# A change to a kernel

A Trainium2 kernel in raw Bass. Each change is traced through the code before it is run; then its result is given, and at the end why.

## The inputs

From the reference program:

~~~python
kernel_name = 'mk_seq_preln_d1_jaxref_r8_5d24b1'
~~~

The reference program's inputs, by name, type and shape:

~~~text
L0_attn_hidden_states: float32 [2, 1024, 128]
L0_attn_queries: float32 [128, 128]
L0_ffn_ln1_w: float32 [128]
L0_ffn_ln2_w: float32 [128]
L0_ffn_wqkv: float32 [192, 128]
L0_ffn_wo: float32 [128, 128]
L0_ffn_gate_w: float32 [8, 128]
L0_ffn_w13: float32 [8, 512, 128]
L0_ffn_w2: float32 [8, 128, 256]
~~~

## The kernel

This version passes the check below. Parts that the changes do not touch are left out, as marked.

~~~python
import concourse.bass as bass
from concourse import mybir
from contextlib import ExitStack
P = 128
B, S, HID = 2, 1024, 128
NH, NKV, HD = 16, 4, 8
REP = NH // NKV
E, FFN = 8, 256
EPS = 1e-5
T = S // P
C2 = 512
NC_ = S // C2
TC = C2 // P
NG = B * NKV
QK0, RQ0, K0, RK0, V0 = 0, 128, 256, 288, 320
WQK = 352
# ... lines 17 to 25 left out
STREAM = [("s", u) for u in S_UNITS]
# ... lines 27 to 84 left out
def build_program(nc, x_in, queries, ln1, ln2, wqk, wo_t, gate_t, w13_t, w2_t,
                  cos_q, sin_q, cos_k, sin_k, out):
    F, FR, BF = mybir.dt.float32, mybir.dt.float32r, mybir.dt.bfloat16
    ALU, ACT, AX = mybir.AluOpType, mybir.ActivationFunctionType, mybir.AxisListType
    ctx = ExitStack()
    with ctx:
        def sb(name, shape, dt=F, scope=ctx):
# ... lines 92 to 99 stand in the diff
        y = sb("y", [P, B * T, HID])
        otok = sb("otok", [P, T, NG, 32])
        w13h, w13l = sb("w13h", [P, E, 2 * FFN], FR), sb("w13l", [P, E, 2 * FFN], FR)
        w2h, w2l = sb("w2h", [P, E, 2, HID], FR), sb("w2l", [P, E, 2, HID], FR)
        qmat = sb("qmat", [P, HID])
        ln1c, ln2c = sb("ln1c", [P, 1]), sb("ln2c", [P, 1])
        wqk_sb = sb("wqk_sb", [P, WQK])
        wo_sb = sb("wo_sb", [P, HID])
        gate_sb = sb("gate_sb", [P, E])
        ident = sb("ident", [P, P])
# ... lines 110 to 119 stand in the diff
        mx2 = sb("mx2", [P, TC, REP])
        neg = sb("neg", [P, NC_, REP, 2, TC])
        m_rows = [sb(f"m_rows{c}", [32, P]) for c in range(NC_)]
        o_sb = [sb(f"o_sb{c}", [P, C2]) for c in range(NC_)]
        o_rec = [sb(f"o_rec{c}", [P, TC, REP]) for c in range(NC_)]
        s_ab = ExitStack()
# ... lines 126 to 147 stand in the diff
        s_c = ExitStack()
        h2h, h2l = sb("h2h", [P, B * S], FR, s_c), sb("h2l", [P, B * S], FR, s_c)
        ot = [sb(f"ot{b}", [P, S], F, s_c) for b in range(B)]
        h2 = sb("h2", [P, B * T, HID], F, s_c)
        h2t = sb("h2t", [P, B * S], F, s_c)
# ... lines 153 to 165 left out
        bank = [ctx.enter_context(nc.psum_tensor(f"bank{i}", [P, C2], F)) for i in range(2)]
        pair = [ctx.enter_context(nc.psum_tensor(f"pair{i}", [P, 2, C2], F)) for i in range(2)]
        obank = [ctx.enter_context(nc.psum_tensor(f"obank{i}", [P, C2], F)) for i in range(2)]
        BK = [bank[0][:, :], bank[1][:, :], pair[0][:, 0, :], pair[0][:, 1, :],
              pair[1][:, 0, :], pair[1][:, 1, :], obank[0][:, :], obank[1][:, :]]
        ld_x = [sem(f"ld_x{b}") for b in range(B)]
        ld_w = sem("ld_w")
        ld_rope = sem("ld_rope")
        ld_moe = sem("ld_moe")
# ... lines 175 to 181 stand in the diff
        a_tr = sem("a_tr")
        a_ht = sem("a_ht")
# ... lines 184 to 196 stand in the diff
        s_ready, s_free = sem("s_ready"), sem("s_free")
        m_neg = sem("m_neg")
        n_hi, n_mx = sem("n_hi"), sem("n_mx")
        n_rc = sem("n_rc")
        ld_m = [[sem(f"ld_m{c}{i}") for i in range(2)] for c in range(NC_)]
# ... lines 202 to 208 left out
        c_var, c_rms = sem("c_var"), sem("c_rms")
# ... lines 210 to 220 left out
        d_o, d_tr = sem("d_o"), sem("d_tr")
        d_acc = sem("d_acc")
        st = sem("st")
# ... lines 224 to 233 stand in the diff
        @block.sync
        def _(sp):
            sp.dma_start(x[:, 0:T, :], x_v[0]).then_inc(ld_x[0], 16)
            for dst, src in ((qmat[:, :], queries), (ln1c[:, :], ln1), (ln2c[:, :], ln2),
                             (wqk_sb[:, :], wqk), (wo_sb[:, :], wo_t), (gate_sb[:, :], gate_t)):
                sp.dma_start(dst, src).then_inc(ld_w, 16)
            sp.dma_start(x[:, T:2 * T, :], x_v[1]).then_inc(ld_x[1], 16)
            for dst, src in ((cq, cos_q), (sq, sin_q), (ck, cos_k), (sk, sin_k)):
                sp.dma_start(dst[:, :], src).then_inc(ld_rope, 16)
# ... lines 243 to 283 stand in the diff
                sp.wait_ge(s_free, idx(n, T0) + 1 if c == 0 else idx(n + 1, T1) + 1)
                for r in range(REP):
                    j = r % 2
                    sp.dma_start(
                        tq_stk[par][r // 2][64 * j + 32:64 * j + 34, C2 * c:C2 * (c + 1)].bitcast(F)
                        .rearrange("p (i n) -> p i n", i=TC),
                        m_rows[c][8 * r:8 * (r + 1), :]).then_inc(ld_m[c][par], 16)
            def period(n, par, s_next=True, t_next=True, m_next=True):
                load_m(n, 1, par)
                if s_next:
                    sp.wait_ge(s_ready, idx(n, NE - 1) + 1)
                    load_s(n + 2, par)
                if t_next:
                    sp.wait_ge(pv_done, NS * n)
# ... lines 298 to 307 stand in the diff
                period(1 + 2 * it, 1)
                period(2 + 2 * it, 0)
            period(5, 1)
            period(6, 0, s_next=False)
            period(7, 1, s_next=False, t_next=False, m_next=False)
            def gate_store(b):
                sp.wait_ge(c_gc, 2 * (b + 1))
                sp.dma_start(g_scr[:, S * b:S * (b + 1)], gate_wt[b][:, :]).then_inc(gw_st, 16)
                sp.wait_ge(gw_st, 16 * (b + 1))
            def chunk(ch, first=False):
                for e in range(E):
                    if not (first and e < 4):
                        sp.wait_ge(d_sw, 2 * E * ch + 2 * (e - 4) + 2)
                    sp.dma_start(wbc[e % 4][:, :], g_scr[e:e + 1, bass.ds(C2 * ch, C2)]
                                 .broadcast_to([P, C2])).then_inc(ld_b[e % 4], 16)
                    if e == 5 and not first:
                        result(ch - 1)
            def result(ch):
                sp.wait_ge(d_acc, ch + 1)
                sp.dma_start(out_v[bass.ds(TC * ch, TC), :, :].rearrange("t p d -> p t d"),
                             x[:, bass.ds(TC * ch, TC), :]).then_inc(st, 16)
            gate_store(0)
            sp.wait_ge(pv_done, NS * NG)
# ... lines 331 to 335 left out
            result(B * NC_ - 1)
            sp.wait_ge(st, 16 * B * NC_)
        @block.gpsimd
        def _(pool):
            pool.memset(ident[:, :], 0.0).then_inc(cst, 1)
# ... lines 341 to 351 stand in the diff
                                   base=0, pattern=[[-1, P]], channel_multiplier=1).then_inc(cst, 1)
            pool.affine_select(out=mask_bf[:, :], in_=mask_bf[:, :], compare_op=ALU.is_ge, fill=MASKED,
# ... lines 354 to 361 stand in the diff
            for i in range(2):
                pool.wait_ge(w_hi, 2 + i)
# ... lines 364 to 376 stand in the diff
                        continue
                    for t in range(2):
                        v = 2 * s + t
# ... lines 380 to 383 left out
                        pool.tensor_tensor(tick[:, 1:2], tick[:, 0:1], tick[:, 0:1], ALU.mult)
                        pool.affine_select(out=blk, in_=blk, compare_op=ALU.is_ge, fill=0.0, base=0,
                                           pattern=[[0, 2], [1, P]], channel_multiplier=-1).then_inc(k_done, 1)
                        if last and v == 2 * C_AT["dve0"][1] + 1:
                            c_root(0)
# ... lines 389 to 395 stand in the diff
            period(NG - 1, last=True)
            def chunk(ch, first=False):
                for m in range(2 * E):
# ... lines 399 to 401 left out
                    pool.tensor_tensor(gl[m % 4][:, :], gg[m % 2][:, :], gh[m % 4][:, :].bitcast(F),
                                       ALU.subtract).then_inc(d_lo, 1)
                    if first and m == C_AT["dve1"][1]:
                        c_root(1)
            chunk(0, first=True)
            with pool.Fori(1, B * NC_) as ch:
# ... lines 408 to 457 stand in the diff
                    act.wait_ge(s_ready, idx(n, O0) + 1 if c == 0 else idx(n + 1, O1) + 1)
                act.copy(o_sb[c][:, :], o_acc[:, :]).then_inc(o_cp, 1)
            def c_ot(b, X):
                for c in range(NC_):
                    act.wait_ge(c_tr, 4 * b + c + 1)
                    act.copy(ot[b][:, C2 * c:C2 * (c + 1)], X[c]).then_inc(c_cp, 1)
            def c_h2t(b, X):
                for c in range(NC_):
                    cs = slice(S * b + C2 * c, S * b + C2 * (c + 1))
                    act.wait_ge(c_tr, 4 * b + 2 + c + 1)
                    act.activation(h2t[:, cs], X[c], ACT.Copy, scale=ln2c[:, 0:1]).then_inc(c_cp, 1)
                    act.activation(h2h[:, cs], X[c], ACT.Copy, scale=ln2c[:, 0:1]).then_inc(c_hi, 1)
# ... lines 470 to 491 left out
            def finish():
                act.copy(out_t[:, :], obank[0][:, :]).then_inc(d_o, 1)
            def hi_part(ch, m, first):
# ... lines 495 to 497 left out
                act.copy(gh[m % 4][:, :], gg[m % 2][:, :]).then_inc(d_hi, 1)
# ... lines 499 to 515 left out
            act.wait_ge(d_dn, 2 * E * B * NC_)
            finish()
        @block.vector
        def _(dve):
            steps = [0]
            def link(ins):
                steps[0] += 1
                ins.then_inc(vq, 1)
                dve.wait_ge(vq, steps[0])
            def variance(b):
                for i in range(T * b, T * (b + 1)):
                    last = dve.bn_stats(stats[:, i, :], x[:, i, :])
                link(last)
# ... lines 529 to 599 stand in the diff
                dve.wait_ge(n_hi, 2 * n + c + 1)
                dve.scalar_tensor_tensor(neg[:, c, :, 1, :].bitcast(FR), src, -1.0, neg[:, c, :, 0, :],
                                         ALU.mult, ALU.subtract).then_inc(m_neg, 1)
            def element(n, half, par, e, no, bk):
                kind, u = STREAM[e]
                dve.wait_ge(s_ready, no + 1)
                src = S_BANKS[bk]
                if kind == "s":
                    i, k0, nb, heads = u
                    w = nb * P
                    dst = mx[:, i // TC, i % TC, heads[0]:heads[-1] + 1] if k0 == 0 \
                        else mx2[:, i - TC, heads[0]:heads[-1] + 1]
                    dve.reduce_max(dst, src[:, 0:w * len(heads)].rearrange("p (h k) -> p h k", h=len(heads)),
                                   AX.X).then_inc(s_free, 1)
# ... lines 614 to 627 left out
            def rows(n, half, par, c, src):
                if not (isinstance(n, int) and n == 0):
                    dve.wait_ge(ld_m[c][1 - par], 64 * (half + par))
                dve.tensor_copy(m_rows[c][:, :], src[0:32, 0:P]).then_inc(s_free, 1)
            def o_norm(n, c, bk):
                src = bk.rearrange("p (i h d) -> p i h d", i=TC, h=REP)
                dve.reciprocal(o_rec[c][:, :, :], src[:, :, :, HD]).then_inc(n_rc, 1)
                dve.wait_ge(n_rc, 2 * n + c + 1)
                dst = otok[:, TC * c:TC * (c + 1), bass.ds(n, 1), :].rearrange("p i g (h d) -> p (i g) h d", h=REP)
                dve.tensor_tensor(dst, src[:, :, :, 0:HD],
                                  o_rec[c][:, :, :].unsqueeze(3).broadcast_to([P, TC, REP, HD]),
                                  ALU.mult).then_inc(s_free, 1)
# ... lines 640 to 650 left out
            def c_stats(b, X):
# ... lines 652 to 659 left out
                dve.scalar_tensor_tensor(r, mv2[:, :, 1], EPS, r, ALU.add, ALU.add).then_inc(c_var, 1)
# ... lines 661 to 671 left out
            def c_shift(b, X):
                dve.wait_ge(c_lg, b + 1)
                src = X[0][:, 0:T * E].rearrange("p (t e) -> p t e", t=T)
# ... lines 675 to 677 left out
            def c_top2(b, X):
# ... lines 679 to 690 left out
                dve.tensor_tensor(gate_w[:, bt[b], :], ex[:, :, :],
                                  r8[:, 1, :].unsqueeze(2).broadcast_to([P, T, E]), ALU.mult).then_inc(c_w, 1)
            def c_gate_rows(b, X):
                for c in range(NC_):
                    dve.wait_ge(c_gt, 2 * b + c + 1)
                    dve.tensor_copy(gate_wt[b][:, C2 * c:C2 * (c + 1)], X[c][0:E, :]).then_inc(c_gc, 1)
# ... lines 697 to 715 left out
            def sum_up(ch):
                dve.wait_ge(d_tr, ch + 1)
                xs = x[:, bass.ds(TC * ch, TC), :].rearrange("p t d -> p (t d)")
                dve.tensor_tensor(xs, xs, obank[1][:, :], ALU.add).then_inc(d_acc, 1)
            def chunk(ch, first=False):
                for m in range(2 * E):
# ... lines 722 to 725 left out
                    dve.tensor_tensor(sw[m % 2][:, :], silu[m % 2][:, :], wbc[e % 4][:, :],
                                      ALU.mult).then_inc(d_sw, 1)
# ... lines 728 to 731 left out
                    dve.tensor_tensor(gg[m % 2][:, :], sw[m % 2][:, :], pair[m % 2][:, 0, :],
                                      ALU.mult).then_inc(d_g, 1)
# ... lines 734 to 737 left out
                    if first:
                        for i, f in enumerate(C_STEPS):
# ... lines 740 to 742 left out
            with dve.Fori(1, B * NC_) as ch:
                chunk(ch)
# ... lines 745 to 804 stand in the diff
                if isinstance(n, int) and n >= NG:
                    pe.wait_ge(s_free, no)
                elif not (isinstance(no, int) and no < NSB):
                    pe.wait_ge(s_free, no - NSB + 1)
                if kind == "s":
# ... lines 810 to 816 stand in the diff
                    last = pe.matmul(o, sq_stk[par][:, P * i:P * (i + 1)],
                                     sk_stk[par][:, heads[0]:heads[0] + nh, P * k0:P * k0 + w],
                                     start=True, stop=not diag)
                    if diag:
                        last = pe.matmul(o[:, :, w - P:w], ident_bf[:, :],
                                         mask_bf[:, :].unsqueeze(1).broadcast_to([P, nh, P]),
                                         start=False, stop=True)
                    last.then_inc(s_ready, 1)
                elif kind == "t":
                    g, c = (n, 0) if e == T0 else (n - 1, 1)
                    pe.wait_ge(m_neg, 2 * g + c + 1)
                    pe.transpose(bk[0:32, 0:P], neg[:, c, :, :, :].rearrange("p h s i -> p (h s i)"),
                                 ident[:, :]).then_inc(s_ready, 1)
# ... lines 830 to 847 left out
            def c_attn(b, X):
                pe.wait_ge(s_free, TAIL if b == 0 else len(_ORDER))
                if b == 1:
                    pe.wait_ge(e_done, NU * NG)
                for c in range(NC_):
                    for i in range(TC):
                        src = otok[:, TC * c + i, NKV * b:NKV * (b + 1), :].rearrange("p g d -> p (g d)")
# ... lines 855 to 886 left out
            def period(n, half, par, first=False, last=False):
                for item in ITEMS:
                    kind, s = item[0], item[1]
# ... lines 890 to 892 left out
                    elif kind == "st":
# ... lines 894 to 896 left out
                        if s == 0 and t == 0:
                            pe.wait_ge(ld_t[par], 16 * 7 * (half + 1))
                        if j == 0 and t == 0:
                            pe.wait_ge(ld_m[c][par], 64 * (half + 1))
# ... lines 901 to 912 left out
                    elif kind == "pv":
                        if s >= LAG:
                            if s - LAG == 0 and not first:
                                pe.wait_ge(o_cp, 2 * n)
                            if s - LAG == TC:
                                pe.wait_ge(o_cp, 2 * n + 1)
                            times_v(n, par, s - LAG)
                        elif not first:
                            times_v(n - 1, 1 - par, NS - LAG + s)
# ... lines 922 to 928 stand in the diff
                period(2 + 2 * it, it + 1, 0)
            period(NG - 1, 3, 1, last=True)
            for s in range(NS - LAG, NS):
                times_v(NG - 1, 1, s)
            pe.wait_ge(w_lo, 3)
            pe.wait_ge(c_lo, 1)
            pe.wait_ge(o_cp, 2 * NG)
# ... lines 936 to 950 left out
            def chunk(ch, first=False):
                for m in range(2 * E):
                    for which, bk, free, ready in ((0, bank[m % 2][:, :], d_s, d_a),
# ... lines 954 to 960 left out
                        last.then_inc(ready, 1)
# ... lines 962 to 985 left out
def _rope_tables():
# ... lines 987 to 990 left out
    cos, sin = np.cos(ang).astype(np.float32), np.sin(ang).astype(np.float32)
    sin = sin * np.where(np.arange(HD) < HD // 2, -1.0, 1.0).astype(np.float32)[:, None]
    scale = np.float32(HD ** -0.5)
    cq, sq = np.tile(cos * scale, (NH, 1)), np.tile(sin * scale, (NH, 1))
# ... lines 995 to 998 left out
def kernel(**inputs):
# ... lines 1000 to 1003 left out
    turned = (np.arange(HD) + HD // 2) % HD
# ... lines 1005 to 1024 left out
    args = [nc.dram_tensor(k, v.shape, mybir.dt.from_np(v.dtype), kind="ExternalInput").ap()
            for k, v in arrays.items()]
    args.append(nc.dram_tensor("result", (B, S, HID), mybir.dt.float32, kind="ExternalOutput").ap())
# ... lines 1028 to 1030 left out
~~~

## The check

Each version is built for the chip and then run in the instruction-level simulator with its race detector on. The run must end, and the outputs must be finite and agree with the reference within bounds. A version can fail by a data race, a semaphore race, a deadlock, NaN or inf, wrong values, a read of memory that it has not written, or a refusal by the build. The simulator fills memory that was never written with NaN and refuses most reads of bytes that still belong to an earlier tile.

## Change 1, to the kernel above

~~~diff
--- before.py
+++ after.py
@@ -92,8 +92,8 @@
             return scope.enter_context(nc.sbuf_tensor(name, shape, dt))
         def sem(name):
             return ctx.enter_context(nc.semaphore(name))
-        q_scr = nc.dram_tensor("q_scr", [NG, P, S], F, kind="Internal").ap()
-        k_scr = nc.dram_tensor("k_scr", [NG, 32, S], F, kind="Internal").ap()
+        q_scr = nc.dram_tensor("q_scr", [4, NG * REP * HD, S], F, kind="Internal").ap()
+        k_scr = nc.dram_tensor("k_scr", [4, NG * HD, S], F, kind="Internal").ap()
         g_scr = nc.dram_tensor("g_scr", [E, B * S], F, kind="Internal").ap()
         v_scr = nc.dram_tensor("v_scr", [NG, P, T * 32], F, kind="Internal").ap()
         x = sb("x", [P, B * T, HID])
@@ -110,10 +110,11 @@
         ident_bf, mask_bf = sb("ident_bf", [P, P], BF), sb("mask_bf", [P, P], BF)
         tick = sb("tick", [P, 2])
         tri = sb("tri", [P, E, E])
-        eps_c, m_half = sb("eps_c", [P, 1]), sb("m_half", [P, T])
+        m_half = sb("m_half", [P, 2, T])
         stats = sb("stats", [P, B * T, 6])
         mv = sb("mv", [P, B * T, 2])
-        var_t, rstd = sb("var_t", [P, B * T]), sb("rstd", [P, B * T])
+        var_t = sb("var_t", [P, B, 2, T])
+        rstd = sb("rstd", [P, B, 2, T])
         rms = sb("rms", [P, B * T])
         gate_w = sb("gate_w", [P, B * T, E])
         mx = sb("mx", [P, NC_, TC, REP])
@@ -126,22 +127,31 @@
         w13r, w2r = sb("w13r", [P, E, 2 * FFN], F, s_ab), sb("w2r", [P, E, 2, HID], F, s_ab)
         sk_stk = [sb(f"sk_stk{i}", [P, REP, S], FR, s_ab) for i in range(2)]
         s_a = ExitStack()
-        h_a = [sb(f"h_a{b}", [P, T, HID], F, s_a) for b in range(B)]
-        ht_a = [sb(f"ht_a{b}", [P, S], F, s_a) for b in range(B)]
-        g_sb = [sb(f"g_sb{b}", [P, HID], F, s_a) for b in range(B)]
-        m_sb = [sb(f"m_sb{b}", [P, HID], F, s_a) for b in range(B)]
-        cq, sq = sb("cq", [P, S], F, s_a), sb("sq", [P, S], F, s_a)
-        ck, sk = sb("ck", [64, C2], F, s_a), sb("sk", [64, C2], F, s_a)
-        t_cos, t_sin = sb("t_cos", [P, C2], F, s_a), sb("t_sin", [P, C2], F, s_a)
-        q_hi, q_lo = sb("q_hi", [P, S], FR, s_a), sb("q_lo", [P, S], FR, s_a)
-        k_hi, k_lo = sb("k_hi", [64, C2], FR, s_a), sb("k_lo", [64, C2], FR, s_a)
-        vaug = sb("vaug", [P, NKV, T, 32], F, s_a)
+        h_a, ht_a, g_sb, m_sb, q_hi, q_lo, k_hi, k_lo, vaug = [], [], [], [], [], [], [], [], []
+        for b in range(B):
+            h_a.append(sb(f"h_a{b}", [P, T, HID], F, s_a))
+            ht_a.append(sb(f"ht_a{b}", [P, S], F, s_a))
+            g_sb.append(sb(f"g_sb{b}", [P, HID], F, s_a))
+            m_sb.append(sb(f"m_sb{b}", [P, HID], F, s_a))
+            q_hi.append(sb(f"q_hi{b}", [P, S], FR, s_a))
+            q_lo.append(sb(f"q_lo{b}", [P, S], FR, s_a))
+            k_hi.append(sb(f"k_hi{b}", [64, C2], FR, s_a))
+            k_lo.append(sb(f"k_lo{b}", [64, C2], FR, s_a))
+            if b == 0:
+                cq, sq = sb("cq", [P, S], F, s_a), sb("sq", [P, S], F, s_a)
+                ck, sk = sb("ck", [64, C2], F, s_a), sb("sk", [64, C2], F, s_a)
+                t_cos = [sb(f"t_cos{i}", [P, C2], F, s_a) for i in range(2)]
+                t_sin = sb("t_sin", [P, C2], F, s_a)
+                vaug.append(sb("vaug0", [P, NKV, T, 32], F, s_a))
+        vaug.append(sb("vaug1", [P, NKV, T, 32], F, s_a))
         s_a.close()
         s_b = ExitStack()
         sq_stk = [sb(f"sq_stk{i}", [P, S], FR, s_b) for i in range(2)]
-        tq_stk = [[sb(f"tq_stk{i}{t}", [P, S], FR, s_b) for t in range(2)] for i in range(2)]
-        tk_stk = [sb(f"tk_stk{i}", [P, S], FR, s_b) for i in range(2)]
-        v_stk = [sb(f"v_stk{i}", [P, T, 32], F, s_b) for i in range(2)]
+        tq_stk, tk_stk, v_stk = [], [], []
+        for i in range(2):
+            tq_stk.append([sb(f"tq_stk{i}{t}", [P, S], FR, s_b) for t in range(2)])
+            tk_stk.append(sb(f"tk_stk{i}", [P, S], FR, s_b))
+            v_stk.append(sb(f"v_stk{i}", [P, T, 32], F, s_b))
         pt = sb("pt", [P, NPB, 2, C2], F, s_b)
         s_b.close()
         s_ab.close()
@@ -175,7 +185,6 @@
         cst = sem("cst")
         zeroed = sem("zeroed")
         vq = sem("vq")
-        aq = sem("aq")
         a_var = sem("a_var")
         a_std = sem("a_std")
         a_h = sem("a_h")
@@ -184,13 +193,13 @@
         a_g, a_gs = sem("a_g"), sem("a_gs")
         a_m, a_ms = sem("a_m"), sem("a_ms")
         a_att, a_x1 = sem("a_att"), sem("a_x1")
-        a_qk = sem("a_qk")
-        a_rope = sem("a_rope")
+        a_qk = [sem(f"a_qk{b}") for b in range(B)]
         a_v, a_vs = sem("a_v"), sem("a_vs")
+        a_mul = sem("a_mul")
         a_sum = sem("a_sum")
         a_hi = sem("a_hi")
         a_lo = sem("a_lo")
-        scr = sem("scr")
+        scr = [sem(f"scr{b}") for b in range(B)]
         w_hi, w_lo = sem("w_hi"), sem("w_lo")
         ld_s = [sem(f"ld_s{i}") for i in range(2)]
         ld_t = [sem(f"ld_t{i}") for i in range(2)]
@@ -224,10 +233,10 @@
         block = ctx.enter_context(nc.Block())
         out_v = out.rearrange("b (t p) d -> (b t) p d", p=P)
         x_v = x_in.rearrange("b (t p) d -> b p t d", p=P)
+        SCR_DONE = 16 * (2 * NC_ + 2 * NC_ + 1)
         S_BANKS = [BK[0], BK[1], BK[7]]
         o_acc = obank[0]
-        def tr_bank(b, k, c):
-            return BK[4 * b + (1 if k < 4 else 2) + c]
+        XA = [(BK[0], BK[1], BK[6], BK[7]), (BK[2], BK[3], BK[4], BK[5])]
         BANKS_C = [(BK[0], BK[1]), (BK[3], BK[5])]
         C_AT = {"act": (3, 11, 15, 4, 9, 12), "dve0": (2, 3, 4, 6, 7, 8, 10), "dve1": (5, 6, 7, 10, 11, 12, 15),
                 "pe0": (1, 2, 5, 6, 9), "pe1": (3, 5, 9, 10, 14)}
@@ -243,41 +252,44 @@
             sp.dma_start(w13r[:, :, :], w13_t.rearrange("e h f -> h e f")).then_inc(ld_moe, 16)
             sp.dma_start(w2r[:, :, :, :],
                          w2_t.rearrange("e (t p) h -> p e t h", p=P)).then_inc(ld_moe, 16)
-            for b in range(B):
+            def write_scratch(b):
                 sp.wait_ge(a_hi, 3 * b + 1)
                 sp.wait_ge(a_lo, 3 * b + 1)
-                for part, slots in ((k_hi, (0, 2)), (k_lo, (1, 3))):
-                    for s in slots:
-                        for c in range(NC_):
-                            sp.dma_start(
-                                k_scr[NKV * b:NKV * (b + 1), HD * s:HD * (s + 1), C2 * c:C2 * (c + 1)],
-                                part[32 * c:32 * (c + 1), :].bitcast(F)).then_inc(scr, 16)
+                rows_ = NKV * HD
+                kv = k_scr.rearrange("(s r) m n -> m s r n", r=2)[rows_ * b:rows_ * (b + 1)]
+                for r, part in enumerate((k_hi[b], k_lo[b])):
+                    for c in range(NC_):
+                        sp.dma_start(kv[:, :, r, C2 * c:C2 * (c + 1)],
+                                     part[32 * c:32 * (c + 1), :].bitcast(F).unsqueeze(1)
+                                     .broadcast_to([32, 2, C2])).then_inc(scr[b], 16)
+                qv = q_scr.rearrange("(s r) m n -> m s r n", r=2)[P * b:P * (b + 1)]
                 for c in range(NC_):
                     sp.wait_ge(a_hi, 3 * b + 2 + c)
                     sp.wait_ge(a_lo, 3 * b + 2 + c)
-                    qv = q_scr[NKV * b:NKV * (b + 1)].rearrange("g (h s d) n -> (g h) s d n", h=REP, s=4)
-                    for part, slots in ((q_hi, (0, 1)), (q_lo, (2, 3))):
-                        for s in slots:
-                            sp.dma_start(qv[:, s, :, C2 * c:C2 * (c + 1)],
-                                         part[:, C2 * c:C2 * (c + 1)].bitcast(F)).then_inc(scr, 16)
+                    for s, part in enumerate((q_hi[b], q_lo[b])):
+                        sp.dma_start(qv[:, s, :, C2 * c:C2 * (c + 1)],
+                                     part[:, C2 * c:C2 * (c + 1)].bitcast(F).unsqueeze(1)
+                                     .broadcast_to([P, 2, C2])).then_inc(scr[b], 16)
                 sp.wait_ge(a_vs, b + 1)
                 sp.dma_start(v_scr[NKV * b:NKV * (b + 1)].rearrange("g p n -> p g n"),
-                             vaug[:, :, :, :].rearrange("p g t n -> p g (t n)")).then_inc(scr, 16)
-                sp.wait_ge(scr, 16 * 17 * (b + 1))
+                             vaug[b][:, :, :, :].rearrange("p g t n -> p g (t n)")).then_inc(scr[b], 16)
+            def q_rows(n, r):
+                return q_scr[:, bass.ds(REP * HD * n + HD * r, HD), :]
+            def k_rows(n):
+                return k_scr[:, bass.ds(HD * n, HD), :]
             def load_s(n, par):
-                sp.dma_start(sq_stk[par][:, :].bitcast(F), q_scr[bass.ds(n, 1), :, :]).then_inc(ld_s[par], 16)
                 for r in range(REP):
-                    sp.dma_start(sk_stk[par][32 * r:32 * (r + 1), r, :].bitcast(F),
-                                 k_scr[bass.ds(n, 1), :, :]).then_inc(ld_s[par], 16)
+                    sp.dma_start(sq_stk[par][32 * r:32 * (r + 1), :].bitcast(F), q_rows(n, r)).then_inc(ld_s[par], 16)
+                    sp.dma_start(sk_stk[par][32 * r:32 * (r + 1), r, :].bitcast(F), k_rows(n)).then_inc(ld_s[par], 16)
             def load_t(n, par):
                 for t in range(2):
                     for j in range(2):
                         r = 2 * t + j
                         sp.dma_start(tq_stk[par][t][64 * j:64 * j + 32, :].bitcast(F),
-                                     q_scr[bass.ds(n, 1), 32 * r:32 * (r + 1), :]).then_inc(ld_t[par], 16)
+                                     q_rows(n, r)).then_inc(ld_t[par], 16)
                 for j in range(2):
                     sp.dma_start(tk_stk[par][64 * j:64 * j + 32, :].bitcast(F),
-                                 k_scr[bass.ds(n, 1), :, :]).then_inc(ld_t[par], 16)
+                                 k_rows(n)).then_inc(ld_t[par], 16)
                 sp.dma_start(v_stk[par][:, :, :].rearrange("p t n -> p (t n)"),
                              v_scr[bass.ds(n, 1), :, :]).then_inc(ld_t[par], 16)
             def load_m(n, c, par):
@@ -298,10 +310,15 @@
                     load_t(n + 1, 1 - par)
                 if m_next:
                     load_m(n + 1, 0, 1 - par)
+            write_scratch(0)
             sp.wait_ge(zeroed, 2)
-            for par in range(2):
-                load_s(par, par)
-                load_t(par, par)
+            sp.wait_ge(scr[0], SCR_DONE)
+            load_s(0, 0)
+            load_t(0, 0)
+            load_s(1, 1)
+            write_scratch(1)
+            sp.wait_ge(scr[1], SCR_DONE)
+            load_t(1, 1)
             load_m(0, 0, 0)
             period(0, 0, t_next=False)
             with sp.Fori(0, 2) as it:
@@ -341,11 +358,8 @@
             pool.memset(ident_bf[:, :], 0.0).then_inc(cst, 1)
             pool.memset(mask_bf[:, :], 0.0).then_inc(cst, 1)
             pool.memset(tri[:, :, :], 1.0).then_inc(cst, 1)
-            pool.memset(eps_c[:, :], EPS).then_inc(cst, 1)
             pool.memset(tick[:, :], 0.0).then_inc(cst, 1)
-            pool.memset(m_half[:, :], -0.5)
-            for i in range(2):
-                pool.memset(sk_stk[i][:, :, :].bitcast(F), 0.0).then_inc(zeroed, 1)
+            pool.memset(m_half[:, :, :], -0.5).then_inc(cst, 1)
             pool.wait_ge(cst, 6)
             for m in (ident, ident_bf):
                 pool.affine_select(out=m[:, :], in_=m[:, :], compare_op=ALU.not_equal, fill=1.0,
@@ -354,8 +368,26 @@
                                base=0, pattern=[[-1, P]], channel_multiplier=1).then_inc(cst, 1)
             pool.affine_select(out=tri[:, :, :], in_=tri[:, :, :], compare_op=ALU.is_gt, fill=0.0,
                                base=0, pattern=[[1, E], [-1, E]], channel_multiplier=0).then_inc(cst, 1)
-            pool.memset(vaug[:, :, :, HD:HD + 1], 1.0).then_inc(cst, 1)
-            pool.memset(vaug[:, :, :, HD + 1:32], 0.0).then_inc(cst, 1)
+            for b in range(B):
+                pool.memset(vaug[b][:, :, :, HD:HD + 1], 1.0).then_inc(cst, 1)
+                pool.memset(vaug[b][:, :, :, HD + 1:32], 0.0).then_inc(cst, 1)
+            def power(b, n):
+                pool.wait_ge(a_var, n)
+                pool.tensor_tensor(rstd[:, b, :, :], var_t[:, b, :, :], m_half[:, :, :],
+                                   ALU.pow).then_inc(a_std, 1)
+            def zero(i):
+                pool.memset(sk_stk[i][:, :, :].bitcast(F), 0.0).then_inc(zeroed, 1)
+            power(0, 1)
+            power(1, 2)
+            zero(0)
+            power(0, 3)
+            power(1, 4)
+            zero(1)
+            for i in range(2):
+                pool.wait_ge(scr[i], SCR_DONE)
+                for j in range(2):
+                    pool.wait_ge(cst, 14 + 2 * i + j)
+                    pool.memset(tk_stk[i][64 * j + 32:64 * j + 34, :].bitcast(F), 1.0).then_inc(cst, 1)
             pool.wait_ge(w_hi, 1)
             pool.tensor_tensor(w2l[:, :, :, :], w2r[:, :, :, :], w2h[:, :, :, :].bitcast(F),
                                ALU.subtract).then_inc(w_lo, 1)
@@ -364,13 +396,6 @@
                 e0, e1 = i * E // 2, (i + 1) * E // 2
                 pool.tensor_tensor(w13l[:, e0:e1, :], w13r[:, e0:e1, :],
                                    w13h[:, e0:e1, :].bitcast(F), ALU.subtract).then_inc(w_lo, 1)
-            pool.wait_ge(scr, 16 * 17 * B)
-            pool.wait_ge(w_lo, 3)
-            for i in range(2):
-                for j in range(2):
-                    pool.wait_ge(cst, 12 + 2 * i + j)
-                    pool.memset(tk_stk[i][64 * j + 32:64 * j + 34, :].bitcast(F), 1.0).then_inc(cst, 1)
-            pool.wait_ge(cst, 16)
             def period(n, last=False):
                 for s, (c, j) in enumerate(SLOTS):
                     if not DIAG[s]:
@@ -389,7 +414,7 @@
             def c_root(b):
                 pool.wait_ge(c_var, b + 1)
                 r = rms[:, T * b:T * (b + 1)]
-                pool.tensor_tensor(r, r, m_half[:, :], ALU.pow).then_inc(c_rms, 1)
+                pool.tensor_tensor(r, r, m_half[:, 0, :], ALU.pow).then_inc(c_rms, 1)
             period(0)
             with pool.Fori(1, NG - 1) as n:
                 period(n)
@@ -408,50 +433,42 @@
                 chunk(ch)
         @block.scalar
         def _(act):
-            act.wait_ge(cst, 12)
-            def root(b, n):
-                act.wait_ge(a_var, n)
-                act.activation(var_t[:, T * b:T * (b + 1)], var_t[:, T * b:T * (b + 1)], ACT.Sqrt,
-                               bias=eps_c[:, 0:1]).then_inc(a_std, 1)
-            def copy_t(b, dst, k, scale=None):
-                for c in range(NC_):
-                    act.wait_ge(a_tr, k + c + 1)
-                    src = tr_bank(b, k, c)
+            def copy_t(b, n, banks, scale=None):
+                for c in range(NC_):
+                    act.wait_ge(a_tr, 2 * n + c + 1)
+                    dst = ht_a[b][:, C2 * c:C2 * (c + 1)]
                     if scale is None:
-                        act.copy(dst[:, C2 * c:C2 * (c + 1)], src).then_inc(a_ht, 1)
+                        act.copy(dst, banks[c]).then_inc(a_ht, 1)
                     else:
-                        act.activation(dst[:, C2 * c:C2 * (c + 1)], src, ACT.Copy,
-                                       scale=scale).then_inc(a_ht, 1)
-            root(0, 1)
-            root(1, 2)
-            copy_t(0, ht_a[0], 0)
-            copy_t(1, ht_a[1], 2)
-            root(0, 3)
-            root(0, 4)
-            root(1, 5)
-            root(1, 6)
+                        act.activation(dst, banks[c], ACT.Copy, scale=scale).then_inc(a_ht, 1)
+            for b in range(B):
+                X = XA[b]
+                act.wait_ge(a_g, b + 1)
+                act.copy(g_sb[b][:, :], X[0][:, 0:HID]).then_inc(a_gs, 1)
+                copy_t(b, b, X[1:3])
+                act.wait_ge(a_m, b + 1)
+                act.copy(m_sb[b][:, :], X[3][:, 0:HID]).then_inc(a_ms, 1)
+            for b in range(B):
+                copy_t(b, B + b, XA[b][2:4], ln1c[:, 0:1])
+            for b in range(B):
+                act.wait_ge(a_sum, 3 * b + 1)
+                act.copy(k_hi[b][:, :], t_cos[(3 * b) % 2][0:64, :]).then_inc(a_hi, 1)
+                act.wait_ge(a_sum, 3 * b + 2)
+                act.copy(q_hi[b][:, 0:C2], t_cos[(3 * b + 1) % 2][:, :]).then_inc(a_hi, 1)
+                act.wait_ge(a_v, b + 1)
+                act.wait_ge(cst, 14)
+                act.copy(vaug[b][:, :, :, 0:HD].rearrange("p g t d -> p t g d"),
+                         XA[b][2][:, 0:T * NKV * HD].rearrange("p (t g d) -> p t g d", t=T, g=NKV)
+                         ).then_inc(a_vs, 1)
+                act.wait_ge(a_sum, 3 * b + 3)
+                act.copy(q_hi[b][:, C2:S], t_cos[(3 * b + 2) % 2][:, :]).then_inc(a_hi, 1)
             act.wait_ge(ld_moe, 32)
             act.copy(w2h[:, :, :, :], w2r[:, :, :, :]).then_inc(w_hi, 1)
             for i in range(2):
                 e0, e1 = i * E // 2, (i + 1) * E // 2
                 act.copy(w13h[:, e0:e1, :], w13r[:, e0:e1, :]).then_inc(w_hi, 1)
-            act.wait_ge(ld_w, 16 * 6)
-            copy_t(0, ht_a[0], 4, ln1c[:, 0:1])
-            copy_t(1, ht_a[1], 6, ln1c[:, 0:1])
-            for b in range(B):
-                if b:
-                    act.wait_ge(scr, 16 * 17)
-                act.wait_ge(a_sum, 3 * b + 1)
-                act.copy(k_hi[:, :], t_cos[0:64, :]).then_inc(a_hi, 1)
-                act.wait_ge(a_sum, 3 * b + 2)
-                act.copy(q_hi[:, 0:C2], t_cos[:, :]).then_inc(a_hi, 1)
-                act.wait_ge(a_v, b + 1)
-                act.copy(vaug[:, :, :, 0:HD].rearrange("p g t d -> p t g d"),
-                         BK[4 * b + 2][:, 0:T * NKV * HD].rearrange("p (t g d) -> p t g d", t=T, g=NKV)
-                         ).then_inc(a_vs, 1)
-                act.wait_ge(a_sum, 3 * b + 3)
-                act.copy(q_hi[:, C2:S], t_cos[:, :]).then_inc(a_hi, 1)
-            act.wait_ge(scr, 16 * 17 * B)
+            act.wait_ge(scr[0], SCR_DONE)
+            act.wait_ge(scr[1], SCR_DONE)
             def o_copy(n, c):
                 act.wait_ge(pv_done, NS * n + (TC if c == 0 else NS))
                 if not (isinstance(n, int) and n == 0):
@@ -529,71 +546,63 @@
                 for i in range(T * b, T * (b + 1)):
                     last = dve.bn_aggr(mv[:, i, :], stats[:, i, :])
                 link(last)
-            def inverse_root(b, n):
-                dve.wait_ge(a_std, n)
-                link(dve.reciprocal(rstd[:, T * b:T * (b + 1)], var_t[:, T * b:T * (b + 1)]))
+                dve.tensor_scalar(var_t[:, b, 0, :], mv[:, bt[b], 1], EPS, None, ALU.add)
+                dve.tensor_scalar(var_t[:, b, 1, :], mv[:, bt[b], 1], 1.0 + EPS, EPS * EPS,
+                                  ALU.mult, ALU.add).then_inc(a_var, 1)
+            def normalise(b, dst, which, ready=None):
+                for i in range(T):
+                    k = T * b + i
+                    last = dve.tensor_scalar(dst(i), x[:, k, :], mv[:, k, 0:1],
+                                             rstd[:, b, which, i:i + 1], ALU.subtract, ALU.mult)
+                    if ready is not None and i % TC == TC - 1:
+                        last.then_inc(ready, 1)
             bt = [slice(T * b, T * (b + 1)) for b in range(B)]
             for b in range(B):
                 dve.wait_ge(ld_x[b], 16)
                 variance(b)
-                dve.tensor_copy(var_t[:, bt[b]], mv[:, bt[b], 1]).then_inc(a_var, 1)
-            for b in range(B):
-                inverse_root(b, b + 1)
-                for i in range(T):
-                    k = T * b + i
-                    last = dve.tensor_scalar(h_a[b][:, i, :], x[:, k, :], mv[:, k, 0:1], rstd[:, k:k + 1],
-                                             ALU.subtract, ALU.mult)
-                last.then_inc(a_h, 1)
-            for b in range(B):
-                dve.wait_ge(a_g, b + 1)
-                dve.tensor_copy(g_sb[b][:, :], BK[4 * b][:, 0:HID]).then_inc(a_gs, 1)
-            for b in range(B):
-                dve.wait_ge(a_m, b + 1)
-                dve.tensor_copy(m_sb[b][:, :], BK[4 * b + 3][:, 0:HID]).then_inc(a_ms, 1)
+                dve.wait_ge(a_std, b + 1)
+                normalise(b, lambda i: h_a[b][:, i, :], 0, a_h)
             for b in range(B):
                 for c in range(NC_):
                     dve.wait_ge(a_att, 2 * b + c + 1)
                     xs = x[:, T * b + TC * c:T * b + TC * (c + 1), :].rearrange("p t d -> p (t d)")
-                    last = dve.tensor_tensor(xs, xs, BK[4 * b + c], ALU.add)
+                    last = dve.tensor_tensor(xs, xs, XA[b][c], ALU.add)
                     last.then_inc(a_x1, 1)
                 dve.wait_ge(a_x1, 2 * (b + 1))
                 variance(b)
-                dve.tensor_copy(var_t[:, bt[b]], mv[:, bt[b], 1]).then_inc(a_var, 1)
-                inverse_root(b, 3 + 2 * b)
-                link(dve.tensor_tensor(rms[:, bt[b]], rstd[:, bt[b]], rstd[:, bt[b]], ALU.mult))
-                dve.tensor_tensor(var_t[:, bt[b]], rms[:, bt[b]], mv[:, bt[b], 1], ALU.mult).then_inc(a_var, 1)
-                for i in range(T):
-                    k = T * b + i
-                    last = dve.tensor_scalar(y[:, k, :], x[:, k, :], mv[:, k, 0:1], rstd[:, k:k + 1],
-                                             ALU.subtract, ALU.mult)
-                link(last)
-                dve.wait_ge(a_std, 4 + 2 * b)
-                link(dve.reciprocal(rms[:, bt[b]], var_t[:, bt[b]]))
-                dve.wait_ge(a_ms, b + 1)
-                for i in range(T):
-                    k = T * b + i
-                    last = dve.tensor_scalar(h_a[b][:, i, :], y[:, k, :], rms[:, k:k + 1], None, ALU.mult)
-                last.then_inc(a_h, 1)
+                dve.wait_ge(a_std, B + b + 1)
+                normalise(b, lambda i: h_a[b][:, i, :], 1, a_h)
+            normalise(0, lambda i: y[:, i, :], 0)
             dve.wait_ge(ld_rope, 64)
-            def rotate(n, rows, direct, turned, cos, sin, hi, lo, b):
-                dve.wait_ge(a_qk, n + 1)
+            def lo_part(n):
+                b, i = n // 3, n % 3
+                t = t_cos[n % 2]
+                dve.wait_ge(a_hi, n + 1)
+                if i == 0:
+                    dve.tensor_tensor(k_lo[b][:, :], t[0:64, :], k_hi[b][:, :].bitcast(F),
+                                      ALU.subtract).then_inc(a_lo, 1)
+                else:
+                    cs = slice(C2 * (i - 1), C2 * i)
+                    dve.tensor_tensor(q_lo[b][:, cs], t[:, :], q_hi[b][:, cs].bitcast(F),
+                                      ALU.subtract).then_inc(a_lo, 1)
+            for n in range(3 * B):
+                b, i = n // 3, n % 3
+                X = XA[b]
+                if i == 0:
+                    rows_, direct, turned, cos, sin = 64, X[2][0:64, :], X[3][0:64, :], ck[:, :], sk[:, :]
+                else:
+                    cs = slice(C2 * (i - 1), C2 * i)
+                    rows_, direct, turned, cos, sin = P, X[0], X[1], cq[:, cs], sq[:, cs]
+                tc_, ts_ = t_cos[n % 2][0:rows_, :], t_sin[0:rows_, :]
+                dve.wait_ge(a_qk[b], i + 1)
+                dve.tensor_tensor(tc_, direct, cos, ALU.mult)
+                dve.tensor_tensor(ts_, turned, sin, ALU.mult).then_inc(a_mul, 1)
                 if n:
-                    dve.wait_ge(a_hi, n)
-                last = dve.tensor_tensor(t_cos[0:rows, :], direct, cos, ALU.mult)
-                link(dve.tensor_tensor(t_sin[0:rows, :], turned, sin, ALU.mult))
-                last = dve.tensor_tensor(t_cos[0:rows, :], t_cos[0:rows, :], t_sin[0:rows, :], ALU.add)
-                last.then_inc(a_sum, 1)
-                dve.wait_ge(a_hi, n + 1)
-                dve.tensor_tensor(lo, t_cos[0:rows, :], hi.bitcast(F), ALU.subtract).then_inc(a_lo, 1)
-                dve.wait_ge(a_lo, n + 1)
-            for b in range(B):
-                X = BK[4 * b:4 * b + 4]
-                rotate(3 * b, 64, X[2][0:64, :], X[3][0:64, :], ck[:, :], sk[:, :],
-                       k_hi[:, :], k_lo[:, :], b)
-                for c in range(NC_):
-                    cs = slice(C2 * c, C2 * (c + 1))
-                    rotate(3 * b + 1 + c, P, X[0], X[1], cq[:, cs], sq[:, cs], q_hi[:, cs], q_lo[:, cs], b)
-            dve.wait_ge(scr, 16 * 17 * B)
+                    lo_part(n - 1)
+                dve.wait_ge(a_mul, n + 1)
+                dve.tensor_tensor(tc_, tc_, ts_, ALU.add).then_inc(a_sum, 1)
+            lo_part(3 * B - 1)
+            normalise(1, lambda i: y[:, T + i, :], 0)
             def negate(n, c):
                 src = mx[:, c, :, :].rearrange("p i h -> p h i")
                 dve.tensor_scalar(neg[:, c, :, 0, :].bitcast(FR), src, -1.0, None, ALU.mult).then_inc(n_hi, 1)
@@ -745,60 +754,69 @@
             sum_up(B * NC_ - 1)
         @block.tensor
         def _(pe):
-            pe.wait_ge(cst, 12)
-            def transposes(b, k):
-                for c in range(NC_):
+            pe.wait_ge(cst, 14)
+            def transposes(b, n, banks):
+                for c in range(NC_):
+                    pe.wait_ge(a_h, 2 * n + c + 1)
                     for i in range(TC):
-                        last = pe.transpose(tr_bank(b, k, c)[:, P * i:P * (i + 1)],
-                                            h_a[b][:, TC * c + i, :], ident[:, :])
+                        last = pe.transpose(banks[c][:, P * i:P * (i + 1)], h_a[b][:, TC * c + i, :],
+                                            ident[:, :])
                     last.then_inc(a_tr, 1)
             for b in range(B):
-                pe.wait_ge(a_h, b + 1)
+                X = XA[b]
                 for i in range(T):
-                    last = pe.matmul(BK[4 * b][:, 0:HID], h_a[b][:, i, :], h_a[b][:, i, :],
+                    if i % TC == 0:
+                        pe.wait_ge(a_h, 2 * b + i // TC + 1)
+                    last = pe.matmul(X[0][:, 0:HID], h_a[b][:, i, :], h_a[b][:, i, :],
                                      start=i == 0, stop=i == T - 1)
                 last.then_inc(a_g, 1)
-                transposes(b, 2 * b)
-            pe.wait_ge(ld_w, 16 * 6)
-            for b in range(B):
+                transposes(b, b, X[1:3])
+                if b == 0:
+                    pe.wait_ge(ld_w, 16 * 6)
                 pe.wait_ge(a_gs, b + 1)
-                pe.matmul(BK[4 * b + 3][:, 0:HID], qmat[:, :], g_sb[b][:, :], start=True,
+                pe.matmul(X[3][:, 0:HID], qmat[:, :], g_sb[b][:, :], start=True,
                           stop=True).then_inc(a_m, 1)
-            for b in range(B):
                 pe.wait_ge(a_ms, b + 1)
-                pe.wait_ge(a_ht, 2 * (b + 1))
-                for c in range(NC_):
+                for c in range(NC_):
+                    pe.wait_ge(a_ht, 2 * b + c + 1)
                     for i in range(TC):
                         t = TC * c + i
-                        last = pe.matmul(BK[4 * b + c][:, P * i:P * (i + 1)], ht_a[b][:, P * t:P * (t + 1)],
+                        last = pe.matmul(X[c][:, P * i:P * (i + 1)], ht_a[b][:, P * t:P * (t + 1)],
                                          m_sb[b][:, :], start=True, stop=True)
                     last.then_inc(a_att, 1)
-            for b in range(B):
-                pe.wait_ge(a_h, B + b + 1)
-                transposes(b, 2 * B + 2 * b)
-            for b in range(B):
-                X = BK[4 * b:4 * b + 4]
+            def project_k(b):
+                X = XA[b]
                 pe.wait_ge(a_ht, 2 * B + 2 * (b + 1))
                 for bk, w0 in ((X[2], K0), (X[3], RK0)):
                     for c in range(NC_):
                         last = pe.matmul(bk[32 * c:32 * (c + 1), :], wqk_sb[:, w0:w0 + 32],
                                          ht_a[b][:, C2 * c:C2 * (c + 1)], start=True, stop=True)
-                last.then_inc(a_qk, 1)
-                for c in range(NC_):
-                    if c:
-                        pe.wait_ge(a_sum, 3 * b + 2)
-                    for bk, w0 in ((X[0], QK0), (X[1], RQ0)):
-                        last = pe.matmul(bk, wqk_sb[:, w0:w0 + P], ht_a[b][:, C2 * c:C2 * (c + 1)],
-                                         start=True, stop=True)
-                    last.then_inc(a_qk, 1)
-                    if c == 0:
-                        pe.wait_ge(a_sum, 3 * b + 1)
-                        for i in range(T):
-                            last = pe.matmul(X[2][:, 32 * i:32 * (i + 1)], ht_a[b][:, P * i:P * (i + 1)],
-                                             wqk_sb[:, V0:V0 + 32], start=True, stop=True)
-                        last.then_inc(a_v, 1)
-            pe.wait_ge(a_lo, 3 * B)
-            pe.wait_ge(a_vs, B)
+                last.then_inc(a_qk[b], 1)
+            def project_q(b, c):
+                if c:
+                    pe.wait_ge(a_sum, 3 * b + 2)
+                for bk, w0 in ((XA[b][0], QK0), (XA[b][1], RQ0)):
+                    last = pe.matmul(bk, wqk_sb[:, w0:w0 + P], ht_a[b][:, C2 * c:C2 * (c + 1)],
+                                     start=True, stop=True)
+                last.then_inc(a_qk[b], 1)
+            def project_v(b):
+                pe.wait_ge(a_sum, 3 * b + 1)
+                for i in range(T):
+                    last = pe.matmul(XA[b][2][:, 32 * i:32 * (i + 1)], ht_a[b][:, P * i:P * (i + 1)],
+                                     wqk_sb[:, V0:V0 + 32], start=True, stop=True)
+                last.then_inc(a_v, 1)
+            transposes(0, B, XA[0][2:4])
+            project_k(0)
+            project_q(0, 0)
+            transposes(1, B + 1, XA[1][2:4])
+            project_v(0)
+            project_q(0, 1)
+            project_k(1)
+            project_q(1, 0)
+            project_v(1)
+            project_q(1, 1)
+            pe.wait_ge(a_lo, 3)
+            pe.wait_ge(a_vs, 1)
             def element(n, half, par, e, no, bk):
                 kind, u = STREAM[e]
                 bk = S_BANKS[bk]
@@ -810,7 +828,7 @@
                     i, k0, nb, heads = u
                     w = nb * P
                     if UNIT_OF[e] == 0:
-                        pe.wait_ge(ld_s[par], 16 * 5 * (half + 1))
+                        pe.wait_ge(ld_s[par], 16 * 8 * (half + 1))
                     diag = k0 + nb - 1 == i
                     nh = len(heads)
                     o = bk[:, 0:w * nh].rearrange("p (h k) -> p h k", h=nh)
@@ -922,7 +940,9 @@
             for e in range(NE):
                 if issued(0, e):
                     element(0, 0, 0, e, idx(0, e), bank_no(0, e))
-            pe.wait_ge(cst, 16)
+            pe.wait_ge(cst, 18)
+            pe.wait_ge(a_lo, 3 * B)
+            pe.wait_ge(a_vs, B)
             period(0, 0, 0, first=True)
             with pe.Fori(0, 3) as it:
                 period(1 + 2 * it, it, 1)
~~~

### Trace

1. The hunks, in order.
- Scratch: `q_scr` becomes [4, 256, 1024] and `k_scr` [4, 64, 1024].
- Small tiles: `eps_c` goes; `m_half` is [P,2,T]; `var_t` and `rstd` are [P,B,2,T].
- Phase A tiles: per-batch `q_hi/q_lo/k_hi/k_lo/vaug`, two `t_cos`, and a new order in `s_a` and `s_b`.
- Semaphores: `aq` and `a_rope` go, `a_mul` is new, `a_qk` and `scr` are per batch.
- `SCR_DONE`; `XA` replaces `tr_bank`.
- SP: `write_scratch`, row views, 8 DMAs per `load_s`, batch 0 loads before batch 1 scratch.
- Pool: `cst` counts, `power`, `zero`, `tk_stk` ones moved.
- `c_root` index.
- Act, DVE and PE phase A rewritten; PE `ld_s` and `cst` waits changed.

2. Space. Permanent bytes per partition: `x`, `y`, `otok` 24576; `w13h/l` 32768; `w2h/l` 16384, giving 73728. `qmat` 512, `wqk_sb` 1408, `wo_sb` 512, `gate_sb` 32, `ident` 512, the bf16 pair 512 and `tri` 256 give 77472. `m_half` 64, `stats` 384, `mv` 128, `var_t` 128, `rstd` 128, `rms` 64, `gate_w` 512, `mx` 128, `mx2` 64 and `neg` 256 give 79328. `m_rows` 1024, `o_sb` 4096 and `o_rec` 128 give 84576; `ln1c`, `ln2c` and `tick` add at most 96 padded, so 84672. `s_ab` is 16384+8192+32768 = 57344, giving 142016. New `s_a` is 69632 (step 3). Total 211648 against 208 KiB = 212992, which the Trainium skill's SBUF page gives as approximately usable. It fits by about 1,200 bytes. The `s_b` size depends on `NPB`, left out, but `s_b` did not grow.

3. Overlay map, offsets from the start of `s_a`: `h_a0` 0, `ht_a0` 4096, `g_sb0` 8192, `m_sb0` 8704, `q_hi0` 9216, `q_lo0` 13312, `k_hi0` 17408, `k_lo0` 19456 to 21504; `cq` 21504, `sq` 25600, `ck` 29696, `sk` 31744, `t_cos0` 33792, `t_cos1` 35840, `t_sin` 37888, `vaug0` 39936; batch 1 from 44032 to 69632. `s_b`: `sq_stk0` 0, `sq_stk1` 4096, `tq_stk00` 8192, `tq_stk01` 12288, `tk_stk0` 16384, `v_stk0` 20480 to 21504; `tq_stk10` 21504 through `v_stk1` ending 34816; then `pt`.

4. Do the early loads hit live batch 1 data? After `sp.wait_ge(scr[0], SCR_DONE)` SP runs `load_s(0, 0)`, `load_t(0, 0)`, `load_s(1, 1)`. These reach 21504 and stop exactly at the end of `k_lo0`. `load_t(1, 1)` covers `cq`, `sq`, `ck`, `sk` and half of `t_cos0`, and waits for `scr[1]`. `pt` is first written by Act, after both `scr` waits.

5. Are all batch 0 readers finished at `scr[0]` = 144? SP waited `a_hi` 3, `a_lo` 3 and `a_vs` 1. `lo_part(2)` follows the add of n=2, which needed `a_qk[0]` 3, hence `project_q(0, 1)`, the last PE read of `ht_a0`. `project_v(0)` is earlier on PE. `h_a0` was last read by `transposes(0, B, ...)`, earlier still. The scratch DMAs' own reads are covered by the full count. DMA count: K 2×2, Q 2×2, V 1 = 9, matching `16 * (2 * NC_ + 2 * NC_ + 1)`.

6. Scratch contents. Old Q row inside a group was 32h + 8s + d with hi in slots 0,1 and lo in 2,3. Now `(s r)` with `qv[:, s, :, ...]` sends hi to 0,1 and lo to 2,3. K: `kv[:, :, r, ...]` sends hi to 0,2 and lo to 1,3, as before. `q_rows(n, r)` is [4,8,S] flattened slot-major onto 32 partitions, so partition 8s+d is right. `k_rows(7)` takes rows 56 to 63 of 64. The broadcast is on the source, with partitions in dim 0; the DMA page of the Trainium skill permits a repeated source. A 3-D side against a 2-D SBUF side already occurs (`m_rows` to `p i n`).
Does `load_s(1, 1)` read rows that `write_scratch(1)` writes? It reads Q rows 32 to 63 and K rows 8 to 15, while the writes start at Q row 128 and K row 32. They are disjoint in every slot, though interleaved by slot.

7. `ld_s`: 4×2 DMAs = 128, matching `16 * 8 * (half + 1)`. `ld_t`: 4+2+1 = 7, unchanged. `sk_stk` is zeroed before `zeroed` reaches 2.

8. `cst`: six memsets give 6. The old wait of 12 equals 6 + four selects + two `vaug` memsets, so the new one is 6+4+4 = 14. The `tk_stk` memsets wait 14, 15, 16, 17 and end at 18, which PE awaits. The rows written, 32:34 and 96:98, are disjoint from the loads' 0:32 and 64:96. `tk_stk0` lies over batch 0 tiles only, after `scr[0]`; `tk_stk1` comes after `scr[1]`.

9. Statistics. `a_var` counts 1 to 4 match `power(0,1)`, `(1,2)`, `(0,3)`, `(1,4)`; `a_std` waits are 1, 2, 3, 4. The second `var_t` write follows the `a_std` wait that proves Pool read the first. Value: (v+e)^-½ times (v/(v+e)+e)^-½ equals (v(1+e)+e²)^-½, which is what `1.0 + EPS, EPS * EPS` gives. `variance` links the last `bn_aggr` before reading `mv`. `y` uses column 0, the old first `rstd`.

10. PSUM for b=0, X=(0,1,6,7): the Gram matrix in 0, transposes in 1 and 6, M in 7. Attention c=0 writes bank 0 after `a_gs` 1; c=1 writes bank 1 after `a_ht` 2, whose first copy drained it. Phase 2 transposes use 6 and 7, drained by `a_ht` 2 and `a_ms` 1. `a_h` waits are 1,2 / 3,4 / 5,6 / 7,8, with two increments per `normalise`. `project_k` waits `a_ht` 6 and 8. `project_q(0, 0)` reuses banks 0 and 1 after the DVE adds, ordered by `a_h` 5. `project_v` waits `a_sum` 3b+1, so banks X[2] and X[3] have been read.

11. Deadlock? Act runs `copy_t(1, 3)` before `k_hi[0]`; its transposes precede `project_v(0)` on PE and need only DVE's `a_h` 7 and 8, earlier than the rotation loop. DVE n=1 needs `a_hi` 1 after `a_sum` 1. For n=3, `a_qk[1]` 1 needs `project_k(1)`, behind `project_q(0, 1)`, which waits `a_sum` 2. `lo_part(2)` needs `a_hi` 3, behind `a_v` 1, which waits only `a_sum` 1. For n=5, `a_qk[1]` 3 needs `a_sum` 5, the add of n=4. No cycle.

12. `t_cos[n % 2]` at n was last read by Act's hi n-2 and by `lo_part(n-2)`; the latter ran in trip n-1 after `a_hi` n-1. At n=2 that is `a_hi` 1. `a_mul` n+1 orders both products before the add. Each product has one PSUM input, which the PSUM page allows.

13. Removed waits. Act's `ld_w` for `ln1c`: `a_tr` 5 comes from PE after its `ld_w` wait. DVE's `scr` wait: the DVE lines shown write no `s_b` tile. PE starts elements after `a_lo` 3 and `a_vs` 1 on banks 0, 1 and 7, all batch 0; DVE may still read 2 and 3 and Act 4. `pe.wait_ge(a_lo, 3 * B)` and `pe.wait_ge(a_vs, B)` precede `period(0, ...)`, which first uses the pairs.

14. No fault appears. The riskiest new access is the batch 0 stack loads running beside batch 1's phase A; the `scr[0]` wait and the 21504-byte boundary close it. Residual risks are the thin space margin and the omitted users of `rms` or `rstd`. The forecast is a pass.

Verdict before the run: it passes the check (chance of passing: 84 in 100).

### Result

The version failed with a data race.

~~~text
RaceCondition: Single-core race (core 0)
WRITE(t_sin) without proper synchronization with prior op READ(t_sin) which is DVE instruction #119, but this WRITE is only synchronized with DVE instructions through #118.
Prior Instruction I-1753 : DVE TensorTensor wait:S[a_mul]>=1 out=[dt.float32@t_cos0_set:[[512, 64], [1, 512]]] in=[dt.float32@t_cos0_set:[[512, 64], [1, 512]], dt.float32@t_sin_set:[[512, 64], [1, 512]]] op=AluOpType.add  update:S[a_sum]++1
Current Instruction I-1756 : DVE TensorTensor out=[dt.float32@t_sin_set:[[512, 128], [1, 512]]] in=[dt.float32@bank1_set:[[512, 128], [1, 512]], dt.float32@sq_set:[[1024, 128], [1, 512]]] op=AluOpType.mult  update:S[a_mul]++1
~~~

## Trying a fix

The message gives the prior read of `t_sin` as DVE instruction #119, the add of trip n=0, and the unsafe write as I-1756, the `turned` product of n=1; that write is ordered only after #118. The removed `rotate` waited `a_hi` n and `a_lo` n+1 between trips. In the new loop `lo_part(n - 1)`, with its `a_hi` wait, comes after both products, `a_qk[0]` 2 depends on no sum, and `a_mul` 1 covers only the product. `t_cos` alternates but `t_sin` is one tile. A repair must make the products of n wait for add n-1, whose increment is `a_sum` n. The same wait orders rewriting `t_cos[n % 2]` after `lo_part(n - 2)`. A second `t_sin` would need 2048 bytes against the about 1,200 left.

~~~diff
--- before.py
+++ after.py
@@ -596,4 +596,6 @@
                 tc_, ts_ = t_cos[n % 2][0:rows_, :], t_sin[0:rows_, :]
                 dve.wait_ge(a_qk[b], i + 1)
+                if n:
+                    dve.wait_ge(a_sum, n)
                 dve.tensor_tensor(tc_, direct, cos, ALU.mult)
                 dve.tensor_tensor(ts_, turned, sin, ALU.mult).then_inc(a_mul, 1)
~~~

Add n-1 raises `a_sum` to n before trip n starts its products, so the read of `t_sin` and the earlier `lo_part(n - 2)` are both complete. The awaited increment stands earlier on DVE and depends on nothing later, so no cycle arises, and no tile or count changes. The remaining risk is a fault hidden behind this one, chiefly the batch 0 stack loads beside batch 1 scratch writes, or the thin space margin. A pass is more likely than not. Chance of passing: 80 in 100.

The patched version failed with a data race.

~~~text
RaceCondition: Serialization hazard (Pool instruction with Q7 core 2 writing SBUF partitions 32-47 then Pool instruction with Q7 core 0 writing SBUF partitions 32-47): the earlier instruction is Pool instruction #25 and engine Pool is only synchronized with Pool instructions through #24 when the current instruction issues; two Q7 cores both reading, or both writing, the same 16 SBUF partitions at the same time can corrupt data and hang the Pool engine (seen on trn2 hardware). Make the Pool engine wait for the earlier instruction's completion before it issues the current one.
Earlier instruction:
I-555 :  PL Memset out=[dt.float32@sk_stk1_set:[[4096, 128], [1, 4096]]] mode=Const constant=0  update:S[zeroed]++1
Current instruction:
I-558 :  PL Memset wait:S[cst]>=14 out=[dt.float32@tk_stk0_set+32768:[[1024, 2], [1, 1024]]] mode=Const constant=1065353216  update:S[cst]++1
~~~

### A second try, on top of the first

The `t_sin` race is gone: Pool reached the `tk_stk0` memset, which waits for `scr[0]` and so for all batch 0 rotations. The fault it hid now shows. Pool #25 is `zero(1)`, where Q7 core 2 writes partitions 32-47 of `sk_stk1`. I-558 starts at partition 32, so core 0 writes that same group. Its `cst` 14 is raised by Pool instructions earlier than #25 and does not cover it; Pool is ordered only through #24. Change 1 moved these memsets up and lost their `w_lo` 3 wait. A repair must supply `zeroed` 2 first. The same slip follows the loop: change 1 dropped `pool.wait_ge(cst, 16)`, so the memset at partition 96, on core 0, may meet core 6 in the `w2l` subtraction. `cst` 18 closes that; waits between the four already exist.

~~~diff
--- before.py
+++ after.py
@@ -384,4 +384,5 @@
             power(1, 4)
             zero(1)
+            pool.wait_ge(zeroed, 2)
             for i in range(2):
                 pool.wait_ge(scr[i], SCR_DONE)
@@ -389,4 +390,5 @@
                     pool.wait_ge(cst, 14 + 2 * i + j)
                     pool.memset(tk_stk[i][64 * j + 32:64 * j + 34, :].bitcast(F), 1.0).then_inc(cst, 1)
+            pool.wait_ge(cst, 18)
             pool.wait_ge(w_hi, 1)
             pool.tensor_tensor(w2l[:, :, :, :], w2r[:, :, :, :], w2h[:, :, :, :].bitcast(F),
~~~

`zeroed` 2 is the completion of #25, and `cst` 18 that of the last of the four offset memsets (14 + 4). Both are raised by earlier Pool instructions, so neither wait can deadlock, and no count changes. The printed Pool work after them starts at partition 0 as far as it shows. The remaining risk is a third hidden fault after the batch 0 loads, such as a lost order in omitted lines. A pass is likely. Chance of passing: 79 in 100.

The patched version passed the check.

The check passed with all three waits in place, and no run tested `pool.wait_ge(cst, 18)` alone; the Q7 message names only the first offset memset. The patched version was not run on a chip. Both reported faults are gone and the change is kept. The two Pool waits remove a hazard that is real on trn2; the `a_sum` wait likely only quiets the check, for the reason given below. That wait also asks more than the `t_cos` product needs from trip 2 on, which is only the completion of `lo_part(n - 2)`.

## Why change 1 failed

Two rules decide. For DVE, the check does not take queue order alone as synchronisation between two conflicting instructions, same-engine write-after-read included. Before the change Act raised `a_hi` n only after `a_sum` n, so `rotate`'s wait covered the previous add.

On the chip the PSUM page calls VectorE's queue strict FIFO, the Vector page draws an instruction's last input as consumed before its drain, and another product stands between the two. The Vector page's measured hazard is read-after-write, so likely only the checker objects to the DVE pair (not run on a chip).

For Pool, the Q7 cores are counted from the operand's start partition, and the Trainium skill's GPSIMD page says that consecutive Pool instructions are no barrier between cores. Two cores both reading, or both writing, one group of 16 partitions at the same time are a real hazard on trn2. Before the change `w_lo` 3, raised by later Pool work than the zeroing, stood before the offset memsets, and `cst` 16 after them.

The trace in hindsight. Step 12 went wrong. It says "`a_mul` n+1 orders both products before the add" and never asks what orders that add before the next write of the single `t_sin`. Trips 2 and 5 had cover through `a_sum` 2 and 5; trips 1, 3 and 4 had none.

The same step closes `t_cos` with "the latter ran in trip n-1 after `a_hi` n-1". That is the issue order of `lo_part(n-2)`, not its completion. At n=3 and n=4 `project_k(1)` and `project_q(1, 0)` add no later `a_sum` wait, so the DVE reads of `lo_part(1)` and `lo_part(2)` were uncovered too, though no message names them. The patched version's `a_sum` wait covers both tiles.

Step 8 checks the offset memsets by `cst` counts and by rows against the loads, not by which Q7 core writes them. Step 13's list of removed waits leaves out Pool's `w_lo` 3 and `cst` 16, the two that kept these memsets apart from full-partition work. Step 14's "No fault appears" rests on both gaps. Neither message is about the batch 0 stack loads that it called riskiest.

To carry over. When a serial DVE loop is software-pipelined and its end-of-trip waits go, list for every reused scratch tile, the undoubled one first, the wait that proves its last read complete before the next write; this check asks it of same-engine reads too. When Pool work moves, compare the start partitions of its compute instructions, and wherever two of them have different Q7 cores both reading, or both writing, the same 16 partitions, find the wait or the explicit drain that completes the earlier before the later issues.
